# Decoder layer with state-space scan, causal latent attention and routed experts

A Trainium2 kernel in raw Bass, and a series of changes to it. Each change is traced through the code, then its result is given.

The kernel runs four batches of 512 tokens through a state-space branch, causal attention and a gated feed-forward, and scatters routed token rows into `rows_dram` for `expert_block`. `PLAN` gives each engine a list of tasks over 64 steps per phase, with offsets that let a phase work on neighbouring batches at once. Each task in `COUNT` increments its own semaphore in `S`, and `done(task, b, i)` turns a batch and an index into the count that a consumer waits for. PSUM banks are handed out by `BANK`, and the PE waits for the previous occupant's reader before it writes one again. On the DVE all normalisation statistics pass through a single buffer, `st6`, which `bn_stats` writes and `bn_aggr` reads.

## The inputs

The reference program's inputs, by name, type and shape:

~~~text
x: float32 [4, 512, 512]
ctx_1024: float32 [4, 512, 256]
L0_attn_W_to_kv: float32 [128, 512]
L0_attn_W_compress: float32 [64, 128]
L0_attn_ln_gamma: float32 [64]
L0_attn_ln_beta: float32 [64]
L0_attn_W_q_comp: float32 [64, 64]
L0_attn_W_kv_comp: float32 [128, 64]
L0_attn_W_comp2lat: float32 [128, 64]
L0_attn_W_out_res: float32 [512, 128]
L0_attn_b_out_res: float32 [512]
L0_xattn_in_proj_w: float32 [512, 256]
L0_xattn_conv_w: float32 [512, 1, 4]
L0_xattn_conv_b: float32 [512]
L0_xattn_x_proj_w: float32 [48, 512]
L0_xattn_dt_proj_w: float32 [512, 16]
L0_xattn_dt_proj_b: float32 [512]
L0_xattn_A_log: float32 [512, 16]
L0_xattn_D: float32 [512]
L0_ffn_gate_w: float32 [32, 512]
L0_ffn_gate_bias: float32 [32]
L0_ffn_w1: float32 [32, 512, 256]
L0_ffn_w2: float32 [32, 256, 512]
L0_ffn_w3: float32 [32, 512, 256]
L0_ffn_shared_gate: float32 [512, 512]
L0_ffn_shared_up: float32 [512, 512]
L0_ffn_shared_down: float32 [512, 512]
~~~

## The kernel

This version passes the check below. Parts that the changes do not touch are left out, as marked.

~~~python
from contextlib import ExitStack
import numpy as np
import concourse.bass as bass
from concourse import mybir
ALU = mybir.AluOpType
ACT = mybir.ActivationFunctionType
F32 = mybir.dt.float32
BF16 = mybir.dt.bfloat16
U32 = mybir.dt.uint32
AX_X = mybir.AxisListType.X
P = 128
B, T, D = 4, 512, 512
TT = T // P
KD = D // P
DC, DCTX, NS, RK = 64, 256, 16, 16
DI = 512
CH = DI // P
E, TOPK, G, CAP = 32, 4, 4, 128
FE, FS = 256, 512
KF = FS // P
EPS = 1e-5
NEG = -1e30
STEPS = CH * NS
NK = B * STEPS
ROW = D + 16
W_AT, E_AT, ID_AT = D, D + TOPK, D + 2 * TOPK
FAR = 1.0e6
N_DA, N_CB, N_DBU, N_H, N_HC, N_DT = 2, 2, 3, 2, 3, 7
COUNT = {
    "in_proj": 4, "x_proj": 1, "dt_proj": 4, "b_bcast": NS, "ln0_T": 4, "c_proj": 1, "c_T": 1,
    "qk": 1, "qk_rolled": 1, "v": 1, "score": 4, "p_T": 4, "pv": 4, "attn_out": 4, "y_T": 4,
    "ln2_T": 4, "logits": 1, "earlier": 1, "ffn_gate": 4, "ffn_up": 4, "ffn_down": 4,
    "c_bcast": STEPS, "state_sum": STEPS,
    "u_copy": 4, "conv_tanh": 4, "x_copy": 1, "dt_exp": 4, "ln": 1, "b_copy": NS, "ln0_T_copy": 4,
    "c_affine": 1, "v_copy": 1, "p_exp": 4, "p_T_copy": 4, "pv_copy": 4, "g_tanh": 4,
    "ln2_T_copy": 4, "logits_tanh": 1, "ffn_tanh": 4, "decay": STEPS,
    "conv": 4, "u_gate": 4, "split": 1, "e_round": 4, "dt": 4, "dtu": 4, "ln0_stats": 4,
    "ln0_norm": 4, "c_stats": 1, "c_norm": 1, "rope_cos": 1, "rope_sin": 1, "rope_add": 1,
    "score_max": 4, "x1": 4, "g_norm": 4, "g_mul": 4, "y_sum": 4, "y_gate": 4, "y_add": 4,
    "ln2_stats": 4, "ln2_norm": 4, "route": 1, "slots": 1, "ffn_silu": 4, "ffn_h": 4, "ffn_add": 4,
    "scan": STEPS, "times_c": STEPS,
    "scan_in": STEPS, "e_rest": 4, "log1p": 4, "ln0_rstd": 4, "c_rstd": 1, "x1_rstd": 1, "ln2_rstd": 1,
}
PLAN = {"pe": [], "act": [], "dve": [], "pool": []}
def _plan():
    def put(engine, step, task, i=0, off=1):
        if step >= STEPS:
            step, off = step - STEPS, off - 1
        PLAN[engine].append((step, off, task, i))
    for c in range(CH):
        put("pe", 2 * c, "in_proj", c)
# ... lines 52 to 79 left out
    for t in range(TT):
        put("dve", 10 + t // 2, "ln2_stats", t, -1)
        put("dve", 13 + t // 2, "ln2_norm", t, -1)
        put("pe", 14 + t, "ln2_T", t, -1)
        put("act", 15 + t, "ln2_T_copy", t, -1)
    put("pool", 12, "ln2_rstd", 0, -1)
    put("pe", 19, "logits", 0, -1)
    put("act", 20, "logits_tanh", 0, -1)
    put("dve", 21, "route", 0, -1)
    put("pe", 24, "earlier", 0, -1)
    put("dve", 25, "slots", 0, -1)
    for j in range(TT * TOPK):
        put("pool", 27 + 2 * j, "scatter", j, -1)
    for f in range(KF):
        put("pe", 20 + 3 * f, "ffn_gate", f, -1)
        put("pe", 21 + 3 * f, "ffn_up", f, -1)
        put("act", 21 + 3 * f, "ffn_tanh", f, -1)
        put("dve", 22 + 3 * f, "ffn_silu", f, -1)
        put("dve", 23 + 3 * f, "ffn_h", f, -1)
        put("pe", 34 + f, "ffn_down", f, -1)
        put("dve", 35 + f, "ffn_add", f, -1)
    for t in range(TT):
        put("dve", 27 + 2 * t, "ln0_stats", t)
        put("pool", 28 + 2 * t, "ln0_rstd", t)
        put("dve", 30 + 2 * t, "ln0_norm", t)
        put("pe", 31 + 2 * t, "ln0_T", t)
        put("act", 32 + 2 * t, "ln0_T_copy", t)
    put("pe", 39, "c_proj")
    put("dve", 40, "c_stats")
    put("pool", 41, "c_rstd")
    put("dve", 42, "c_norm")
    put("pe", 43, "c_T")
    put("act", 44, "c_affine")
    put("pe", 45, "qk")
    put("pe", 45, "qk_rolled")
    put("dve", 46, "rope_cos")
    put("dve", 46, "rope_sin")
    put("pe", 46, "v")
    put("act", 47, "v_copy")
    put("dve", 47, "rope_add")
    chain = [("dve", 54, "x1"), ("pe", 54, "attn_out"), ("act", 52, "pv_copy"), ("pe", 52, "pv"),
             ("act", 51, "p_T_copy"), ("pe", 50, "p_T"), ("act", 49, "p_exp"), ("dve", 49, "score_max"),
             ("pe", 48, "score")]
    for engine, step, task in chain:
        for t in range(TT):
            put(engine, step + 2 * t, task, t)
    put("pool", 63, "x1_rstd")
    for engine in PLAN:
        PLAN[engine].sort(key=lambda x: x[0])
_plan()
READER = {
    "in_proj": "u_copy", "x_proj": "x_copy", "dt_proj": "dt_exp", "b_bcast": "b_copy",
    "ln0_T": "ln0_T_copy", "c_proj": "c_norm", "c_T": "c_affine", "qk": "rope_cos",
    "qk_rolled": "rope_sin", "v": "v_copy", "score": "p_exp", "p_T": "p_T_copy", "pv": "pv_copy",
    "attn_out": "x1", "y_T": "y_add", "ln2_T": "ln2_T_copy", "logits": "logits_tanh",
    "earlier": "slots", "ffn_gate": "ffn_silu", "ffn_up": "ffn_h", "ffn_down": "ffn_add",
}
def side_work(engine, phase, step):
    return [(task, phase + off, i) for s, off, task, i in PLAN[engine]
            if s == step and 0 <= phase + off < B]
def _banks():
    rings = {True: [7], False: [5, 6]}
    held, turn, out = {}, {True: 0, False: 0}, {}
    for phase in range(-1, B + 1):
        for step in range(STEPS):
            for key in side_work("pe", phase, step):
# ... lines 146 to 149 left out
                held[bank] = key
    return out
BANK = _banks()
def decoder_layer(nc, x, ctx_t, lat_w, comp_w, qk_w, in_w, xp_w, dtp_w, chan, gate_w, token_b,
                  shared_w, expert_w, const_f, const_b, out, rows_dram):
    stack = ExitStack()
    with stack:
        def sem(name):
            return stack.enter_context(nc.semaphore(name))
        S = {task: sem(f"s_{task}") for task in COUNT}
        def done(task, b, i=0):
            return S[task], b * COUNT[task] + i + 1
        weights_in = sem("weights_in")
        shared_in = [sem(f"shared_in{i}") for i in range(2)]
# ... lines 164 to 178 left out
        with ExitStack() as first:
            def sb(name, shape, dt=F32):
                return first.enter_context(nc.sbuf_tensor(name, shape, dt))
            banks = [first.enter_context(nc.psum_tensor(f"bank{i}", [P, 512], F32)) for i in range(8)]
# ... lines 183 to 215 left out
            wout = sb("wout", [DC, D])
            base = sb("base", [P, 2, TT, D])
            rowx = sb("rowx", [P, TT, ROW])
            xT = sb("xT", [P, KD, T])
            b_all = sb("b_all", [P, NS, T])
            scan_in = sb("scan_in", [P, N_DBU, T])
# ... lines 222 to 245 left out
            probs, probsT = turn_c[:, 0:2, :], turn_c[:, 2:4, :]
            xr = sb("xr", [P, 2, T])
            ctxT = xr
            fth = sb("fth", [P, T])
            st6 = sb("st6", [P, 6])
            mv0 = sb("mv0", [P, TT, 2])
            mvc = sb("mvc", [P, TT, 2])
            mv1 = sb("mv1", [P, TT, 2])
            mv2 = sb("mv2", [P, TT, 2])
            rs0, rsc, rs1, rs2 = (sb(f"rs{i}", [P, TT]) for i in range(4))
            mhalf = sb("mhalf", [P, TT])
            nmax = sb("nmax", [P, TT])
# ... lines 258 to 270 left out
            eif = sb("eif", [P, TT * TOPK])
            hot = sb("hot", [P, TT * TOPK, E])
            prod = sb("prod", [P, TT * TOPK, E])
            chosen = sb("chosen", [P, TT, E], BF16)
            seen = sb("seen", [P, E], BF16)
            wraw = sb("wraw", [P, TT * TOPK])
            wsum = sb("wsum", [P, TT])
            pos = sb("pos", [P, TT * TOPK])
            far = sb("far", [P, TT * TOPK])
            slot = sb("slot", [P, TT * TOPK])
            slot_i = sb("slot_i", [P, TT * TOPK], U32)
            blank_row = rowx[:, 0, :]
            block = first.enter_context(nc.Block())
            @block.sync
            def _(sp):
                sp.dma_start(lat, lat_w).then_inc(weights_in, 16)
                sp.dma_start(cmp_w[:, :], comp_w).then_inc(weights_in, 16)
                sp.dma_start(inw[:, :, :], in_w).then_inc(weights_in, 16)
                sp.dma_start(xpw[:, :, :], xp_w).then_inc(weights_in, 16)
                sp.dma_start(dtw[:, :], dtp_w).then_inc(weights_in, 16)
                sp.dma_start(chn_w[:, :, :], chan).then_inc(weights_in, 16)
                sp.dma_start(cf[:, :], const_f).then_inc(consts_in, 16)
                sp.dma_start(cb16[:, :], const_b).then_inc(consts_in, 16)
                sp.dma_start(wqk[:, :], qk_w).then_inc(weights_in, 16)
                sp.dma_start(gw[:, :, :], gate_w).then_inc(weights_in, 16)
                sp.dma_start(tokb[:, :], token_b).then_inc(weights_in, 16)
                def load_ctx(b):
                    if b:
                        sp.wait_ge(*done("ln0_T", b - 1, TT - 1))
                    sp.dma_start(ctxT[:, :, :], ctx_t[b]).then_inc(ctx_in, 16)
                def load_tile(b, t):
                    if t >= 2:
                        sp.wait_ge(*done("ln0_T", b, t - 2))
                    else:
                        sp.wait_ge(*done("in_proj", b, CH - 1))
                    sp.dma_start(xr[:, t % 2, :], x[b, t]).then_inc(x_tile_in[t % 2], 16)
                def load_batch(b):
                    if b >= 2:
                        sp.wait_ge(stored, 16 * TT * (b - 1))
                    sp.dma_start(base[:, b % 2, :, :], x[b].rearrange("t p d -> p t d")).then_inc(x_batch_in[b % 2], 16)
                def load_shared(b):
                    for f in range(KF):
# ... lines 313 to 320 left out
                def store(b):
                    for t in range(TT):
                        sp.wait_ge(*done("ffn_add", b, t))
                        sp.dma_start(out[(b * TT + t) * P:(b * TT + t + 1) * P, :],
                                     base[:, b % 2, t, :]).then_inc(stored, 16)
                load_ctx(0)
                for phase in range(-1, B + 1):
# ... lines 328 to 348 left out
            def _(pool):
                own = [0]
                def settle(ins):
                    own[0] += 1
                    ins.then_inc(pool_own, 1)
                    pool.wait_ge(pool_own, own[0])
                settle(nc.gpsimd.memset(mhalf[:, :], -0.5))
                settle(nc.gpsimd.memset(upad[:, 0:3], 0.0))
                settle(nc.gpsimd.memset(gs8[:, :, :], NEG))
                settle(nc.gpsimd.memset(seen[:, :], 0.0))
                nc.gpsimd.memset(rowx[:, :, :], 0.0).then_inc(setup, 1)
                pool.wait_ge(setup, 1)
                pool.wait_ge(consts_in, 32)
                nc.gpsimd.tensor_copy(blank_row[:, ID_AT:ID_AT + 1], cf[:, at + 2 * E:at + 2 * E + 1]).then_inc(setup, 1)
                def rstd(out_, var, width, task):
                    settle(nc.gpsimd.tensor_scalar(out_, var, EPS, None, ALU.add))
                    nc.gpsimd.tensor_tensor(out_, out_, mhalf[:, 0:width], ALU.pow).then_inc(S[task], 1)
                def e_rest(b, c):
                    pool.wait_ge(*done("e_round", b, c))
                    nc.gpsimd.tensor_tensor(c4[:, c, :], e4[:, c, :], c4[:, c, :], ALU.subtract).then_inc(S["e_rest"], 1)
                def log1p(b, c):
                    pool.wait_ge(*done("ln", b))
                    pool.wait_ge(*done("e_rest", b, CH - 1))
                    nc.gpsimd.tensor_tensor(c4[:, c, :], e4[:, c, :], c4[:, c, :], ALU.add).then_inc(S["log1p"], 1)
                def ln0_rstd(b, t):
                    pool.wait_ge(*done("ln0_stats", b, t))
                    if b:
                        pool.wait_ge(*done("ln0_norm", b - 1, t))
                    rstd(rs0[:, t:t + 1], mv0[:, t, 1:2], 1, "ln0_rstd")
                def c_rstd(b, i):
                    pool.wait_ge(*done("c_stats", b))
                    rstd(rsc[:, :], mvc[:, :, 1], TT, "c_rstd")
                def x1_rstd(b, i):
                    pool.wait_ge(*done("x1", b, TT - 1))
                    rstd(rs1[:, :], mv1[:, :, 1], TT, "x1_rstd")
                def ln2_rstd(b, i):
                    pool.wait_ge(*done("ln2_stats", b, TT - 1))
                    rstd(rs2[:, :], mv2[:, :, 1], TT, "ln2_rstd")
                def scatter(b, j):
                    pool.wait_ge(*done("slots", b))
                    if b == 0 and j == 0:
                        pool.wait_ge(rows_zeroed, 32)
                    nc.gpsimd.indirect_dma_start(
                        out=rows_dram, out_offset=bass.IndirectOffsetOnAxis(ap=slot_i[:, j:j + 1], axis=0),
                        in_=rowx[:, j // TOPK, :], in_offset=None, bounds_check=E * CAP - 1,
                        oob_is_err=False).then_inc(scattered, 16)
                tasks = dict(e_rest=e_rest, log1p=log1p, ln0_rstd=ln0_rstd, c_rstd=c_rstd,
                             x1_rstd=x1_rstd, ln2_rstd=ln2_rstd, scatter=scatter)
                for phase in range(-1, B + 1):
                    for step in range(STEPS):
# ... lines 399 to 411 left out
            def _(act):
                own = [0]
                def settle(ins):
                    own[0] += 1
                    ins.then_inc(act_own, 1)
                    act.wait_ge(act_own, own[0])
                def bank(task, b, i=0):
                    act.wait_ge(*done(task, b, i))
                    return banks[BANK[(task, b, i)][0]]
                act.wait_ge(weights_in, 16 * 9)
                act.wait_ge(consts_in, 32)
                settle(nc.scalar.activation(a_neg[:, :, :], a_log, ACT.Exp))
                settle(nc.scalar.mul(a_neg[:, :, :], a_neg[:, :, :], -1.0))
                act.wait_ge(weff_psum, 1)
                nc.scalar.copy(weff[:, :, :], banks[5][:, 0:KD * DC].rearrange("p (k c) -> p k c", c=DC)).then_inc(folded, 1)
                act.wait_ge(weff_psum, 2)
                nc.scalar.copy(wout[:, :], banks[6][0:DC, :]).then_inc(folded, 1)
                def u_copy(b, c):
                    if b * CH + c:
                        act.wait_ge(S["conv"], b * CH + c)
                    nc.scalar.copy(upad[:, 3:], bank("in_proj", b, c)[:, :]).then_inc(S["u_copy"], 1)
                def conv_tanh(b, c):
                    act.wait_ge(*done("conv", b, c))
                    if c >= 2:
                        act.wait_ge(*done("u_gate", b, c - 2))
                    nc.scalar.activation(cth[:, c % 2, :], convd[:, c % 2, :], ACT.Tanh, scale=0.5).then_inc(S["conv_tanh"], 1)
                def x_copy(b, i):
                    if b:
                        act.wait_ge(*done("dt_proj", b - 1, CH - 1))
                        act.wait_ge(*done("split", b - 1))
                    nc.scalar.mul(xd[:, :], bank("x_proj", b)[0:DC, :], 0.5).then_inc(S["x_copy"], 1)
# ... lines 443 to 448 left out
                    if c == 0:
                        act.wait_ge(*done("split", b))
                    nc.scalar.activation(dt_of(b, c), z[:, :], ACT.Identity, bias=dt_b(c))
                    settle(nc.scalar.activation(e4[:, c, :], z[:, :], ACT.Abs, bias=dt_b(c)))
                    nc.scalar.activation(e4[:, c, :], e4[:, c, :], ACT.Exp, scale=-1.0).then_inc(S["dt_exp"], 1)
                def ln(b, i):
                    act.wait_ge(*done("e_rest", b, CH - 1))
                    nc.scalar.activation(e4[:, :, :], e4[:, :, :], ACT.Ln, bias=1.0).then_inc(S["ln"], 1)
                def b_copy(b, n):
                    if b:
                        act.wait_ge(S["scan_in"], b * STEPS - NS + n + 1)
                    nc.scalar.copy(b_all[:, n, :], bank("b_bcast", b, n)[:, :]).then_inc(S["b_copy"], 1)
                def ln0_T_copy(b, t):
                    if b >= 2:
                        act.wait_ge(*done("ffn_up", b - 2, KF - 1))
                    elif b == 1:
                        act.wait_ge(*done("c_proj", 0))
                    src = bank("ln0_T", b, t)[:, :].rearrange("p (k c) -> p k c", c=P)
                    nc.scalar.copy(xT[:, :, t * P:(t + 1) * P], src).then_inc(S["ln0_T_copy"], 1)
                def ln2_T_copy(b, t):
                    act.wait_ge(*done("c_proj", min(b + 1, B - 1)))
                    if b == B - 1:
                        act.wait_ge(*done("ffn_up", b - 1, KF - 1))
                    src = bank("ln2_T", b, t)[:, :].rearrange("p (k c) -> p k c", c=P)
                    nc.scalar.copy(xT[:, :, t * P:(t + 1) * P], src).then_inc(S["ln2_T_copy"], 1)
                def c_affine(b, i):
                    if b:
# ... lines 476 to 479 left out
                def v_copy(b, i):
                    act.wait_ge(*done("dt", b, CH - 1))
                    nc.scalar.copy(v_sb, bank("v", b)[:, 0:TT * DC].rearrange("p (t c) -> p t c", c=DC)).then_inc(S["v_copy"], 1)
                def p_exp(b, t):
                    act.wait_ge(*done("score_max", b, t))
# ... lines 485 to 491 left out
                def p_T_copy(b, t):
                    if t >= 2:
                        act.wait_ge(*done("pv", b, t - 2))
                    w = (t + 1) * P
                    nc.scalar.copy(probsT[:, t % 2, 0:w], bank("p_T", b, t)[:, 0:w]).then_inc(S["p_T_copy"], 1)
                def pv_copy(b, t):
                    nc.scalar.copy(oT[:, t * P:(t + 1) * P], bank("pv", b, t)[0:DC, 0:P]).then_inc(S["pv_copy"], 1)
                def g_tanh(b, c):
                    act.wait_ge(*done("g_norm", b, c))
                    if b * CH + c:
                        act.wait_ge(S["y_gate"], b * CH + c)
                    nc.scalar.activation(gt[:, :], gx[:, c, :], ACT.Tanh, scale=0.5).then_inc(S["g_tanh"], 1)
                def logits_tanh(b, i):
                    if b:
                        act.wait_ge(*done("route", b - 1))
                    src = bank("logits", b)[:, 0:TT * E].rearrange("p (t e) -> p t e", e=E)
                    nc.scalar.activation(score[:, :, :], src, ACT.Tanh, scale=0.5).then_inc(S["logits_tanh"], 1)
                def ffn_tanh(b, f):
                    if b * KF + f >= 1:
                        act.wait_ge(S["ffn_h"], b * KF + f)
                    nc.scalar.activation(fth[:, :], bank("ffn_gate", b, f)[:, :], ACT.Tanh, scale=0.5).then_inc(S["ffn_tanh"], 1)
                tasks = dict(u_copy=u_copy, conv_tanh=conv_tanh, x_copy=x_copy, dt_exp=dt_exp, ln=ln, b_copy=b_copy,
                             ln0_T_copy=ln0_T_copy, ln2_T_copy=ln2_T_copy, c_affine=c_affine, v_copy=v_copy, p_exp=p_exp,
                             p_T_copy=p_T_copy, pv_copy=pv_copy, g_tanh=g_tanh, logits_tanh=logits_tanh, ffn_tanh=ffn_tanh)
                for phase in range(-1, B + 1):
# ... lines 517 to 528 left out
            def _(dve):
                own = [0]
                def settle(ins):
                    own[0] += 1
                    ins.then_inc(dve_own, 1)
                    dve.wait_ge(dve_own, own[0])
                def bank(task, b, i=0):
                    dve.wait_ge(*done(task, b, i))
                    return banks[BANK[(task, b, i)][0]]
                V = nc.vector
                dve.wait_ge(weights_in, 16 * 9)
# ... lines 540 to 575 left out
                def e_round(b, c):
                    dve.wait_ge(*done("dt_exp", b, c))
                    if b and c == 0:
                        dve.wait_ge(*done("attn_out", b - 1, TT - 1))
                    V.tensor_scalar(c4[:, c, :], e4[:, c, :], 1.0, -1.0, ALU.add, ALU.add).then_inc(S["e_round"], 1)
                def dt(b, c):
                    dve.wait_ge(*done("log1p", b, c))
                    V.scalar_tensor_tensor(dt_of(b, c), dt_of(b, c), 0.0, c4[:, c, :], ALU.max, ALU.add).then_inc(S["dt"], 1)
                def dtu_(b, c):
                    dve.wait_ge(*done("dt", b, c))
                    if b:
                        dve.wait_ge(S["scan_in"], (b - 1) * STEPS + (c + 1) * NS)
                    V.scalar_tensor_tensor(dtu[:, c, :], u2[:, b % 2, c, :], 0.5, dt_of(b, c), ALU.mult, ALU.mult).then_inc(S["dtu"], 1)
                aggregated = []
                def stats(src, mv, task, b, i=0):
                    if aggregated:
                        dve.wait_ge(*aggregated[-1])
                    aggregated.append(done(task, b, i))
                    settle(V.bn_stats(st6[:, :], src))
                    V.bn_aggr(mv, st6[:, :]).then_inc(S[task], 1)
                def ln0_stats(b, t):
                    dve.wait_ge(x_tile_in[t % 2], 16 * ((b * TT + t) // 2 + 1))
                    stats(xr[:, t % 2, :], mv0[:, t, :], "ln0_stats", b, t)
                def ln0_norm(b, t):
                    dve.wait_ge(*done("ln0_rstd", b, t))
                    V.tensor_scalar(xr[:, t % 2, :], xr[:, t % 2, :], mv0[:, t, 0:1], rs0[:, t:t + 1],
                                    ALU.subtract, ALU.mult).then_inc(S["ln0_norm"], 1)
                def c_stats(b, i):
                    ps = bank("c_proj", b)
                    dve.wait_ge(*aggregated[-1])
                    for t in range(TT - 1):
                        settle(V.bn_stats(st6[:, :], ps[:, t * DC:(t + 1) * DC]))
                        settle(V.bn_aggr(mvc[:, t, :], st6[:, :]))
                    stats(ps[:, (TT - 1) * DC:TT * DC], mvc[:, TT - 1, :], "c_stats", b)
                def c_norm(b, i):
                    dve.wait_ge(*done("c_rstd", b))
                    dve.wait_ge(*done("dt", b, CH - 1))
                    ps = bank("c_proj", b)
                    for t in range(TT):
                        last = V.tensor_scalar(cn[:, t, :], ps[:, t * DC:(t + 1) * DC], mvc[:, t, 0:1], rsc[:, t:t + 1],
                                               ALU.subtract, ALU.mult)
                    last.then_inc(S["c_norm"], 1)
                def rope_cos(b, i):
                    dve.wait_ge(*done("log1p", b, CH - 1))
                    V.tensor_tensor(r_cos, bank("qk", b)[:, :], cos, ALU.mult).then_inc(S["rope_cos"], 1)
                def rope_sin(b, i):
                    V.tensor_tensor(r_sin, bank("qk_rolled", b)[:, :], sin, ALU.mult).then_inc(S["rope_sin"], 1)
                def rope_add(b, i):
                    dve.wait_ge(*done("rope_sin", b))
                    V.tensor_tensor(qT, r_cos[0:DC, :], r_sin[0:DC, :], ALU.add)
                    V.tensor_tensor(kT, r_cos[DC:P, :], r_sin[DC:P, :], ALU.add).then_inc(S["rope_add"], 1)
                def score_max(b, t):
                    ps = bank("score", b, t)
                    w = (t + 1) * P
                    settle(V.tensor_tensor(ps[:, t * P:w], ps[:, t * P:w], cmask, ALU.add))
                    settle(V.tensor_reduce(nmax[:, t:t + 1], ps[:, 0:w], AX_X, ALU.max))
                    V.tensor_scalar(nmax[:, t:t + 1], nmax[:, t:t + 1], -DC ** -0.5, None, ALU.mult).then_inc(S["score_max"], 1)
                def x1(b, t):
                    if t == 0:
                        dve.wait_ge(x_batch_in[b % 2], 16 * (b // 2 + 1))
                    h = base[:, b % 2, t, :]
                    settle(V.tensor_tensor(h, h, bias_out, ALU.add))
                    dve.wait_ge(*done("p_exp", b, t))
                    settle(V.reciprocal(prec[:, t:t + 1], psums[:, t:t + 1]))
                    settle(V.scalar_tensor_tensor(h, bank("attn_out", b, t)[:, :], prec[:, t:t + 1], h, ALU.mult, ALU.add))
                    if b and t == 0:
                        dve.wait_ge(*done("g_norm", b - 1, CH - 1))
                    stats(h, mv1[:, t, :], "x1", b, t)
                def g_norm(b, c):
                    dve.wait_ge(*done("x1_rstd", b))
                    if b:
                        dve.wait_ge(*done("g_mul", b - 1, c))
                    else:
                        dve.wait_ge(weff_psum, 2)
                    V.tensor_scalar(gx[:, c, :], base[:, b % 2, c, :], mv1[:, c, 0:1], rs1[:, c:c + 1],
                                    ALU.subtract, ALU.mult).then_inc(S["g_norm"], 1)
                def g_mul(b, c):
                    dve.wait_ge(*done("g_tanh", b, c))
                    V.scalar_tensor_tensor(gt[:, :], gt[:, :], 1.0, gx[:, c, :], ALU.add, ALU.mult).then_inc(S["g_mul"], 1)
                def y_sum(b, c):
                    dve.wait_ge(S["state_sum"], b * STEPS + (c + 1) * NS)
                    if b * CH + c:
                        dve.wait_ge(S["y_T"], b * CH + c)
                    V.scalar_tensor_tensor(ybuf[:, :], u2[:, b % 2, c, :], skip_d(c), y_ps[:, :], ALU.mult, ALU.add).then_inc(S["y_sum"], 1)
                def y_gate(b, c):
                    dve.wait_ge(*done("y_sum", b, c))
                    dve.wait_ge(*done("g_mul", b, c))
                    V.scalar_tensor_tensor(ybuf[:, :], ybuf[:, :], 0.5, gt[:, :], ALU.mult, ALU.mult).then_inc(S["y_gate"], 1)
                def y_add(b, c):
                    dve.wait_ge(*done("g_norm", b, CH - 1))
                    h = base[:, b % 2, :, c * P:(c + 1) * P]
                    src = bank("y_T", b, c)[:, :].rearrange("p (t c) -> p t c", c=P)
                    V.tensor_tensor(h, h, src, ALU.add).then_inc(S["y_add"], 1)
                def ln2_stats(b, t):
                    dve.wait_ge(*done("y_add", b, CH - 1))
                    stats(base[:, b % 2, t, :], mv2[:, t, :], "ln2_stats", b, t)
                def ln2_norm(b, t):
                    dve.wait_ge(*done("ln2_rstd", b))
                    if t == 0:
                        dve.wait_ge(scattered, 16 * TT * TOPK * b) if b else dve.wait_ge(rows_zeroed, 32)
                    V.tensor_scalar(rowx[:, t, 0:D], base[:, b % 2, t, :], mv2[:, t, 0:1], rs2[:, t:t + 1],
                                    ALU.subtract, ALU.mult).then_inc(S["ln2_norm"], 1)
                def route(b, i):
                    dve.wait_ge(*done("logits_tanh", b))
                    settle(V.tensor_scalar(score[:, :, :], score[:, :, :], 0.5, 0.5, ALU.mult, ALU.add))
                    settle(V.tensor_tensor(score_b[:, :, :], score[:, :, :],
                                           bias_gate.rearrange("p (a e) -> p a e", a=1).to_broadcast([P, TT, E]), ALU.add))
                    for j in range(TT * G):
# ... lines 684 to 739 left out
                def ffn_silu(b, f):
                    dve.wait_ge(*done("ffn_tanh", b, f))
                    V.scalar_tensor_tensor(fth[:, :], fth[:, :], 1.0, bank("ffn_gate", b, f)[:, :], ALU.add, ALU.mult).then_inc(S["ffn_silu"], 1)
# ... lines 743 to 750 left out
                def ffn_add(b, t):
                    h = base[:, b % 2, t, :]
                    V.tensor_tensor(h, h, bank("ffn_down", b, t)[:, :], ALU.add).then_inc(S["ffn_add"], 1)
                tasks = dict(conv=conv, u_gate=u_gate, split=split, e_round=e_round, dt=dt, dtu=dtu_, ln0_stats=ln0_stats,
                             ln0_norm=ln0_norm, c_stats=c_stats, c_norm=c_norm, rope_cos=rope_cos, rope_sin=rope_sin,
                             rope_add=rope_add, score_max=score_max, x1=x1, g_norm=g_norm, g_mul=g_mul, y_sum=y_sum,
                             y_gate=y_gate, y_add=y_add, ln2_stats=ln2_stats, ln2_norm=ln2_norm, route=route, slots=slots,
                             ffn_silu=ffn_silu, ffn_h=ffn_h, ffn_add=ffn_add)
                def times_c(k):
# ... lines 760 to 779 left out
            def _(pe):
                def bank(task, b, i=0):
                    at_, prev = BANK[(task, b, i)]
                    if prev:
                        pe.wait_ge(*done(READER[prev[0]], *prev[1:]))
                    return banks[at_]
                MM = nc.tensor.matmul
                pe.wait_ge(weights_in, 16 * 9)
# ... lines 788 to 804 left out
                def dt_proj(b, c):
                    ps = bank("dt_proj", b, c)
                    pe.wait_ge(*done("x_copy", b))
                    MM(ps[:, :], dtw[:, c * P:(c + 1) * P], xd[0:RK, :], start=True, stop=True).then_inc(S["dt_proj"], 1)
                def b_bcast(b, n):
                    ps = bank("b_bcast", b, n)
                    pe.wait_ge(*done("split", b))
                    MM(ps[:, :], pick[:, n:n + 1].to_broadcast([96, P]), bc_parts[:, b % 2, :], start=True, stop=True).then_inc(S["b_bcast"], 1)
                def turn(ps, src, task, n=KD):
                    for k in range(n):
                        last = nc.tensor.transpose(ps[:, k * P:(k + 1) * P], src(k), ident)
                    last.then_inc(S[task], 1)
                def ln0_T(b, t):
                    ps = bank("ln0_T", b, t)
                    pe.wait_ge(*done("ln0_norm", b, t))
                    turn(ps, lambda k: xr[:, t % 2, k * P:(k + 1) * P], "ln0_T")
                def c_proj(b, i):
                    ps = bank("c_proj", b)
                    pe.wait_ge(*done("ln0_T_copy", b, TT - 1))
                    for t in range(TT):
                        for k in range(KD):
                            last = MM(ps[:, t * DC:(t + 1) * DC], xT[:, k, t * P:(t + 1) * P], weff[:, k, :],
                                      start=(k == 0), stop=(k == KD - 1))
                    last.then_inc(S["c_proj"], 1)
# ... lines 829 to 834 left out
                def qk(b, i):
                    ps = bank("qk", b)
                    pe.wait_ge(*done("c_affine", b))
                    MM(ps[:, :], wqk[:, 0:P], chT, start=True, stop=True).then_inc(S["qk"], 1)
                def qk_rolled(b, i):
                    ps = bank("qk_rolled", b)
                    MM(ps[:, :], wqk[:, P:2 * P], chT, start=True, stop=True).then_inc(S["qk_rolled"], 1)
# ... lines 842 to 846 left out
                def score_(b, t):
                    ps = bank("score", b, t)
                    pe.wait_ge(*done("rope_add", b))
                    MM(ps[:, 0:(t + 1) * P], qT[:, t * P:(t + 1) * P], kT[:, 0:(t + 1) * P], start=True, stop=True).then_inc(S["score"], 1)
                def p_T(b, t):
                    ps = bank("p_T", b, t)
                    pe.wait_ge(*done("p_exp", b, t))
                    turn(ps, lambda k: probs[:, t % 2, k * P:(k + 1) * P], "p_T", t + 1)
# ... lines 855 to 861 left out
                def attn_out(b, t):
                    ps = bank("attn_out", b, t)
                    pe.wait_ge(*done("pv_copy", b, t))
                    MM(ps[:, :], oT[:, t * P:(t + 1) * P], wout[:, :], start=True, stop=True).then_inc(S["attn_out"], 1)
                def y_T(b, c):
                    ps = bank("y_T", b, c)
                    pe.wait_ge(*done("y_gate", b, c))
                    turn(ps, lambda t: ybuf[:, t * P:(t + 1) * P], "y_T", TT)
                def ln2_T(b, t):
                    ps = bank("ln2_T", b, t)
                    pe.wait_ge(*done("ln2_norm", b, t))
                    turn(ps, lambda k: rowx[:, t, k * P:(k + 1) * P], "ln2_T")
# ... lines 874 to 891 left out
                def ffn_in(which, task):
                    def run(b, f):
                        ps = bank(task, b, f)
                        pe.wait_ge(*done("ln2_T_copy", b, TT - 1))
                        pe.wait_ge(shared_in[f % 2], 16 * (b * KF // 2 + f // 2 + 1))
                        for k in range(KD):
                            last = MM(ps[:, :], shw[:, f % 2, which, k * P:(k + 1) * P], xT[:, k, :], start=(k == 0), stop=(k == KD - 1))
                        last.then_inc(S[task], 1)
                    return run
# ... lines 901 to 941 left out
N_W, N_X = 4, 2
F2 = 2 * FE
WCOLS = KD * F2 + FE // P * D
def expert_block(nc, stack, expert_w, const_f, out, rows_dram):
    def sem(name):
        return stack.enter_context(nc.semaphore(name))
# ... lines 948 to 953 left out
    def sb(name, shape, dt=F32):
        return stack.enter_context(nc.sbuf_tensor(name, shape, dt))
# ... lines 956 to 968 left out
    ps = [stack.enter_context(nc.psum_tensor(f"ex_bank{i}", [P, 512], F32)) for i in range(8)]
# ... lines 970 to 980 left out
    def _(sp):
        sp.dma_start(cid[:, 0:P], const_f[:, 0:P]).then_inc(iota_in, 16)
        sp.dma_start(cid[:, P:P + E], const_f[:, 2 * P + 2 * T:2 * P + 2 * T + E]).then_inc(iota_in, 16)
        def load(e, j, again, last):
            if again:
                sp.wait_ge(down, e - N_W + 1)
                sp.wait_ge(ids, e - N_W + 1)
            sp.dma_start(rows[:, j, :], rows_dram[bass.ts(e, CAP), :]).then_inc(r_in[j], 16)
            sp.dma_start(wts[:, j, :], expert_w[bass.ts(e, P), :]).then_inc(w_in[j], 16)
        all_experts(sp, load)
    @block.tensor
    def _(pe):
        MM = nc.tensor.matmul
        def rows_in(e, j, again):
            pe.wait_ge(r_in[j], (e - j) * (16 // N_W) + 16)
            if again or j >= N_X:
                pe.wait_ge(turned_copy, e - N_X + 1)
            for k in range(KD):
                last = nc.tensor.transpose(turn_ps[j % N_X][:, k * P:(k + 1) * P], rows[:, j, k * P:(k + 1) * P], ident)
            last.then_inc(turned, 1)
        def gate_and_up(e, j, again):
            pe.wait_ge(w_in[j], (e - j) * (16 // N_W) + 16)
            pe.wait_ge(turned_copy, e + 1)
            if again or j >= N_X:
                pe.wait_ge(h_done, e - N_X + 1)
            for k in range(KD):
                last = MM(hid_ps[j % N_X][:, :], rowsT[:, j % N_X, k * P:(k + 1) * P], wts[:, j, k * F2:(k + 1) * F2],
                          start=(k == 0), stop=(k == KD - 1))
            last.then_inc(hidden, 1)
        def run(e, j, again, last_one):
            if not last_one:
                wrap = j + 1 == N_W
                rows_in(e + 1, (j + 1) % N_W, again or wrap)
                gate_and_up(e + 1, (j + 1) % N_W, again or wrap)
            pe.wait_ge(h_done, e + 1)
            if again or j >= N_X:
                pe.wait_ge(h_turned_copy, e - N_X + 1)
            for k in range(FE // P):
                last = nc.tensor.transpose(ht_ps[j % N_X][:, k * P:(k + 1) * P], h[:, j % N_X, k * P:(k + 1) * P], ident)
            last.then_inc(h_turned, 1)
            pe.wait_ge(h_turned_copy, e + 1)
            if again or j >= N_X:
                pe.wait_ge(down_copy, e - N_X + 1)
            for k in range(FE // P):
                last = MM(down_ps[j % N_X][:, :], hT[:, j % N_X, k * P:(k + 1) * P],
                          wts[:, j, KD * F2 + k * D:KD * F2 + (k + 1) * D], start=(k == 0), stop=(k == FE // P - 1))
            last.then_inc(down, 1)
        pe.wait_ge(iota_in, 32)
        rows_in(0, 0, False)
        gate_and_up(0, 0, False)
        all_experts(pe, run)
    @block.scalar
    def _(act):
        def copy_rows(e, j, again):
            act.wait_ge(turned, e + 1)
            if again or j >= N_X:
                act.wait_ge(hidden, e - N_X + 1)
            nc.scalar.copy(rowsT[:, j % N_X, :], turn_ps[j % N_X][:, :]).then_inc(turned_copy, 1)
        def run(e, j, again, last_one):
            act.wait_ge(hidden, e + 1)
            if again or j >= N_X:
                act.wait_ge(silu_done, e - N_X + 1)
            nc.scalar.activation(th[:, j % N_X, :], hid_ps[j % N_X][:, 0:FE], ACT.Tanh, scale=0.5).then_inc(tanh_done, 1)
            if not last_one:
                copy_rows(e + 1, (j + 1) % N_W, again or j + 1 == N_W)
            act.wait_ge(h_turned, e + 1)
            if again or j >= N_X:
                act.wait_ge(down, e - N_X + 1)
            nc.scalar.copy(hT[:, j % N_X, :], ht_ps[j % N_X][:, 0:FE]).then_inc(h_turned_copy, 1)
        copy_rows(0, 0, False)
        all_experts(act, run)
    @block.vector
    def _(dve):
        V = nc.vector
        dve.wait_ge(iota_in, 32)
        def run(e, j, again, last_one):
            i = j % N_X
            dve.wait_ge(r_in[j], (e - j) * (16 // N_W) + 16)
            if again or j >= N_X:
                dve.wait_ge(h_done, e - N_X + 1)
            V.scalar_tensor_tensor(w4[:, i, :], rows[:, j, E_AT:E_AT + TOPK], iota[:, bass.ds(e, 1)],
                                   rows[:, j, W_AT:W_AT + TOPK], ALU.is_equal, ALU.mult).then_inc(picked, 1)
            dve.wait_ge(picked, e + 1)
            V.tensor_reduce(wt[:, i:i + 1], w4[:, i, :], AX_X, ALU.add).then_inc(w_done, 1)
            if again or j >= N_X:
                dve.wait_ge(added, 16 * (e - N_X + 1))
            V.tensor_copy(tok[:, i:i + 1], rows[:, j, ID_AT:ID_AT + 1]).then_inc(ids, 1)
            dve.wait_ge(tanh_done, e + 1)
            V.scalar_tensor_tensor(sl[:, i, :], th[:, i, :], 1.0, hid_ps[i][:, 0:FE], ALU.add, ALU.mult).then_inc(silu_done, 1)
            dve.wait_ge(silu_done, e + 1)
            if again or j >= N_X:
                dve.wait_ge(h_turned, e - N_X + 1)
            V.scalar_tensor_tensor(h[:, i, :], sl[:, i, :], wt[:, i:i + 1], hid_ps[i][:, FE:F2], ALU.mult, ALU.mult).then_inc(h_done, 1)
            dve.wait_ge(down, e + 1)
            V.tensor_copy(ob[:, i, :], down_ps[i][:, :]).then_inc(down_copy, 1)
        all_experts(dve, run)
    @block.gpsimd
    def _(pool):
        def run(e, j, again, last_one):
            pool.wait_ge(down_copy, e + 1)
            pool.wait_ge(ids, e + 1)
            if again or j >= 1:
                pool.wait_ge(added, 16 * e)
            nc.gpsimd.indirect_dma_start(
                out=out, out_offset=bass.IndirectOffsetOnAxis(ap=tok[:, j % N_X:j % N_X + 1], axis=0),
                in_=ob[:, j % N_X, :], in_offset=None, bounds_check=B * T + P - 1,
                compute_op=ALU.add).then_inc(added, 16)
        for e in range(E):
            run(e, e % N_W, e >= N_W, e == E - 1)
        pool.wait_ge(added, 16 * E)
def kernel(**inputs):
# ... lines 1092 to 1095 left out
    def rows(w, p=P):
        return w.reshape(-1, p, w.shape[-1]).transpose(1, 0, 2)
    def flat(parts):
        return np.concatenate([p.reshape(p.shape[0], -1) for p in parts], axis=1)
# ... lines 1100 to 1122 left out
    cos = np.tile(np.cos(angle), (4, 1))
# ... lines 1124 to 1142 left out
    args = [nc.dram_tensor(k, v.shape, mybir.dt.from_np(v.dtype), kind="ExternalInput").ap() for k, v in arrays.items()]
    out = nc.dram_tensor("out", (B * T + P, D), F32, kind="ExternalOutput").ap()
    rows_dram = nc.dram_tensor("rows_dram", (E * CAP, ROW), F32, kind="Internal").ap()
# ... lines 1146 to 1149 left out
~~~

## The check

Each version is built for the chip and then run in the instruction-level simulator with its race detector on. The run must end, and the outputs must be finite and agree with the reference within bounds. A version can fail by a data race (a PSUM bank conflict among them), a semaphore race, a deadlock, NaN or inf, wrong values, a read of memory that it has not written, or a refusal by the build. The simulator fills memory that was never written with NaN and refuses most reads of bytes that still belong to an earlier tile.

## Change 1, to the kernel above

~~~diff
--- before.py
+++ after.py
@@ -602,7 +602,6 @@
                                     ALU.subtract, ALU.mult).then_inc(S["ln0_norm"], 1)
                 def c_stats(b, i):
                     ps = bank("c_proj", b)
-                    dve.wait_ge(*aggregated[-1])
                     for t in range(TT - 1):
                         settle(V.bn_stats(st6[:, :], ps[:, t * DC:(t + 1) * DC]))
                         settle(V.bn_aggr(mvc[:, t, :], st6[:, :]))
~~~

The change removes the wait on `aggregated[-1]` that `c_stats` made before its loop of `bn_stats` and `bn_aggr`. Two things are to be checked: whether the preceding `bn_aggr` has finished reading `st6` before the first `bn_stats` of `c_stats` overwrites it, and whether the `c_proj` wait in `bank("c_proj", b)` follows from the completion of every earlier `stats` call in the DVE's order.

`PLAN` gives the DVE `ln2_stats` at steps 10 and 11, `ln0_stats` at 27, 29, 31 and 33, `c_stats` at 40 and `x1` from 54 on. The last reader of `st6` before `c_stats` of batch b is thus the `bn_aggr` of `ln0_stats(b, 3)`, which brings `S["ln0_stats"]` to 4b + 4. Pool's `ln0_rstd` waits for that count, and at step 36 the DVE's `ln0_norm(b, 3)` waits `done("ln0_rstd", b, t)`. The DVE has passed that wait when it reaches step 40, so the read is over.

`bank("c_proj", b)` waits for `S["c_proj"]` at b + 1. The PE's `c_proj` waits `done("ln0_T_copy", b, TT - 1)`, that copy waits for `ln0_T(b, 3)`, and the transposes wait `done("ln0_norm", b, t)`. Earlier calls are covered too, because `stats` still waits on `aggregated[-1]` before its own `bn_stats`, which chains every call to the one before it. Inside the loop `settle` completes all six instructions, so every write of `st6` follows a finished read.

Verdict: it passes the check.

Result: the version passed the check.

## Change 2, on top of change 1

~~~diff
--- before.py
+++ after.py
@@ -99,11 +99,11 @@
         put("pe", 34 + f, "ffn_down", f, -1)
         put("dve", 35 + f, "ffn_add", f, -1)
     for t in range(TT):
-        put("dve", 27 + 2 * t, "ln0_stats", t)
-        put("pool", 28 + 2 * t, "ln0_rstd", t)
-        put("dve", 30 + 2 * t, "ln0_norm", t)
-        put("pe", 31 + 2 * t, "ln0_T", t)
-        put("act", 32 + 2 * t, "ln0_T_copy", t)
+        put("dve", 26 + 2 * t, "ln0_stats", t)
+        put("pool", 27 + 2 * t, "ln0_rstd", t)
+        put("dve", 28 + 2 * t, "ln0_norm", t)
+        put("pe", 29 + 2 * t, "ln0_T", t)
+        put("act", 30 + 2 * t, "ln0_T_copy", t)
     put("pe", 39, "c_proj")
     put("dve", 40, "c_stats")
     put("pool", 41, "c_rstd")
@@ -280,6 +280,7 @@
             slot = sb("slot", [P, TT * TOPK])
             slot_i = sb("slot_i", [P, TT * TOPK], U32)
             blank_row = rowx[:, 0, :]
+            print("sbuf left", nc.sbuf_bytes_remaining)
             block = first.enter_context(nc.Block())
             @block.sync
             def _(sp):
@@ -360,7 +361,7 @@
                 pool.wait_ge(setup, 1)
                 pool.wait_ge(consts_in, 32)
                 nc.gpsimd.tensor_copy(blank_row[:, ID_AT:ID_AT + 1], cf[:, at + 2 * E:at + 2 * E + 1]).then_inc(setup, 1)
-                def rstd(out_, var, width, task):
+                def rstd(out_, var, width, task, b, i):
                     settle(nc.gpsimd.tensor_scalar(out_, var, EPS, None, ALU.add))
                     nc.gpsimd.tensor_tensor(out_, out_, mhalf[:, 0:width], ALU.pow).then_inc(S[task], 1)
                 def e_rest(b, c):
@@ -374,16 +375,16 @@
                     pool.wait_ge(*done("ln0_stats", b, t))
                     if b:
                         pool.wait_ge(*done("ln0_norm", b - 1, t))
-                    rstd(rs0[:, t:t + 1], mv0[:, t, 1:2], 1, "ln0_rstd")
+                    rstd(rs0[:, t:t + 1], mv0[:, t, 1:2], 1, "ln0_rstd", b, t)
                 def c_rstd(b, i):
                     pool.wait_ge(*done("c_stats", b))
-                    rstd(rsc[:, :], mvc[:, :, 1], TT, "c_rstd")
+                    rstd(rsc[:, :], mvc[:, :, 1], TT, "c_rstd", b, 0)
                 def x1_rstd(b, i):
                     pool.wait_ge(*done("x1", b, TT - 1))
-                    rstd(rs1[:, :], mv1[:, :, 1], TT, "x1_rstd")
+                    rstd(rs1[:, :], mv1[:, :, 1], TT, "x1_rstd", b, 0)
                 def ln2_rstd(b, i):
                     pool.wait_ge(*done("ln2_stats", b, TT - 1))
-                    rstd(rs2[:, :], mv2[:, :, 1], TT, "ln2_rstd")
+                    rstd(rs2[:, :], mv2[:, :, 1], TT, "ln2_rstd", b, 0)
                 def scatter(b, j):
                     pool.wait_ge(*done("slots", b))
                     if b == 0 and j == 0:
@@ -458,6 +459,11 @@
                     if b:
                         act.wait_ge(S["scan_in"], b * STEPS - NS + n + 1)
                     nc.scalar.copy(b_all[:, n, :], bank("b_bcast", b, n)[:, :]).then_inc(S["b_copy"], 1)
+                def turned(task_in, task, buffer):
+                    def run(b, t):
+                        src = bank(task_in, b, t)[:, :].rearrange("p (k c) -> p k c", c=P)
+                        nc.scalar.copy(xT[:, :, t * P:(t + 1) * P], src).then_inc(S[task], 1)
+                    return run
                 def ln0_T_copy(b, t):
                     if b >= 2:
                         act.wait_ge(*done("ffn_up", b - 2, KF - 1))
@@ -586,16 +592,12 @@
                     if b:
                         dve.wait_ge(S["scan_in"], (b - 1) * STEPS + (c + 1) * NS)
                     V.scalar_tensor_tensor(dtu[:, c, :], u2[:, b % 2, c, :], 0.5, dt_of(b, c), ALU.mult, ALU.mult).then_inc(S["dtu"], 1)
-                aggregated = []
-                def stats(src, mv, task, b, i=0):
-                    if aggregated:
-                        dve.wait_ge(*aggregated[-1])
-                    aggregated.append(done(task, b, i))
+                def stats(src, mv, task):
                     settle(V.bn_stats(st6[:, :], src))
                     V.bn_aggr(mv, st6[:, :]).then_inc(S[task], 1)
                 def ln0_stats(b, t):
                     dve.wait_ge(x_tile_in[t % 2], 16 * ((b * TT + t) // 2 + 1))
-                    stats(xr[:, t % 2, :], mv0[:, t, :], "ln0_stats", b, t)
+                    stats(xr[:, t % 2, :], mv0[:, t, :], "ln0_stats")
                 def ln0_norm(b, t):
                     dve.wait_ge(*done("ln0_rstd", b, t))
                     V.tensor_scalar(xr[:, t % 2, :], xr[:, t % 2, :], mv0[:, t, 0:1], rs0[:, t:t + 1],
@@ -605,7 +607,7 @@
                     for t in range(TT - 1):
                         settle(V.bn_stats(st6[:, :], ps[:, t * DC:(t + 1) * DC]))
                         settle(V.bn_aggr(mvc[:, t, :], st6[:, :]))
-                    stats(ps[:, (TT - 1) * DC:TT * DC], mvc[:, TT - 1, :], "c_stats", b)
+                    stats(ps[:, (TT - 1) * DC:TT * DC], mvc[:, TT - 1, :], "c_stats")
                 def c_norm(b, i):
                     dve.wait_ge(*done("c_rstd", b))
                     dve.wait_ge(*done("dt", b, CH - 1))
@@ -639,7 +641,7 @@
                     settle(V.scalar_tensor_tensor(h, bank("attn_out", b, t)[:, :], prec[:, t:t + 1], h, ALU.mult, ALU.add))
                     if b and t == 0:
                         dve.wait_ge(*done("g_norm", b - 1, CH - 1))
-                    stats(h, mv1[:, t, :], "x1", b, t)
+                    stats(h, mv1[:, t, :], "x1")
                 def g_norm(b, c):
                     dve.wait_ge(*done("x1_rstd", b))
                     if b:
@@ -667,7 +669,7 @@
                     V.tensor_tensor(h, h, src, ALU.add).then_inc(S["y_add"], 1)
                 def ln2_stats(b, t):
                     dve.wait_ge(*done("y_add", b, CH - 1))
-                    stats(base[:, b % 2, t, :], mv2[:, t, :], "ln2_stats", b, t)
+                    stats(base[:, b % 2, t, :], mv2[:, t, :], "ln2_stats")
                 def ln2_norm(b, t):
                     dve.wait_ge(*done("ln2_rstd", b))
                     if t == 0:
~~~

The change drops the `aggregated` waits from `stats`, schedules the `ln0` tasks one or two steps earlier, and adds a print, unused `rstd` parameters and an uncalled `turned`. Two things are to be checked: whether every `bn_aggr` finishes reading `st6` before the next `stats` call overwrites it, and whether `ln0_T`, `ffn_up` and `ln0_T_copy` can all advance under the waits of `BANK` and `S["ffn_up"]`.

`stats` is now `settle(V.bn_stats(st6[:, :], src))` and an unsettled `V.bn_aggr(mv, st6[:, :])`. Some callers bring their own order: `ln0_norm(b, t)` sorts ahead of `ln0_stats(b, t + 1)` at step 28 + 2t and waits for `ln0_rstd`, `c_stats` waits for `c_proj`, and `x1` settles three instructions first. `ln2_stats` sits at `10 + t // 2`, so t = 0 and t = 1 are neighbours at step 10. Its one wait, `done("y_add", b, CH - 1)`, is a count of 4 for batch 0, which t = 0 has already passed.

The `bn_stats` of t = 1 therefore writes `st6` with no wait on the `bn_aggr` of t = 0 that reads it. The Trainium skill's VectorE page calls the drain between operations a start-to-start gap and no fence, so queue order is not completion.

`ffn_up` has offset -1, so its batch 0 runs in phase 1 at steps 21 to 30, and `ln0_T_copy` waits on it only from b = 2, at steps 30 to 36 of that phase. Step 10 of phase 1 comes first: the race on `st6` decides.

Verdict: it fails with a data race.

Result: the version failed with a data race.

~~~text
RaceCondition: Single-core race (core 0)
WRITE(st6) without proper synchronization with prior op READ(st6) which is DVE instruction #391, but this WRITE is only synchronized with DVE instructions through #390.
Prior Instruction I-3848 : DVE BNStatsAggregate wait:S[dve_own]>=117 out=[dt.float32@mv2_set:[[8, 128], [1, 2]]] in=[dt.float32@st6_set:[[6, 128], [1, 6]]]  update:S[s_ln2_stats]++1
Current Instruction I-3850 : DVE BNStats wait:S[s_y_add]>=4 out=[dt.float32@st6_set:[[6, 128], [1, 6]]] in=[dt.float32@base_set+512:[[4096, 128], [1, 512]]]  update:S[dve_own]++1
~~~

## Change 3, to the kernel above

This one passes the check and is taken as given; later changes start from it.

~~~diff
--- before.py
+++ after.py
@@ -458,6 +458,11 @@
                     if b:
                         act.wait_ge(S["scan_in"], b * STEPS - NS + n + 1)
                     nc.scalar.copy(b_all[:, n, :], bank("b_bcast", b, n)[:, :]).then_inc(S["b_copy"], 1)
+                def turned(task_in, task, buffer):
+                    def run(b, t):
+                        src = bank(task_in, b, t)[:, :].rearrange("p (k c) -> p k c", c=P)
+                        nc.scalar.copy(xT[:, :, t * P:(t + 1) * P], src).then_inc(S[task], 1)
+                    return run
                 def ln0_T_copy(b, t):
                     if b >= 2:
                         act.wait_ge(*done("ffn_up", b - 2, KF - 1))
~~~

## Change 4, on top of change 3

~~~diff
--- before.py
+++ after.py
@@ -280,6 +280,7 @@
             slot = sb("slot", [P, TT * TOPK])
             slot_i = sb("slot_i", [P, TT * TOPK], U32)
             blank_row = rowx[:, 0, :]
+            print("sbuf left", nc.sbuf_bytes_remaining)
             block = first.enter_context(nc.Block())
             @block.sync
             def _(sp):
@@ -360,7 +361,7 @@
                 pool.wait_ge(setup, 1)
                 pool.wait_ge(consts_in, 32)
                 nc.gpsimd.tensor_copy(blank_row[:, ID_AT:ID_AT + 1], cf[:, at + 2 * E:at + 2 * E + 1]).then_inc(setup, 1)
-                def rstd(out_, var, width, task):
+                def rstd(out_, var, width, task, b, i):
                     settle(nc.gpsimd.tensor_scalar(out_, var, EPS, None, ALU.add))
                     nc.gpsimd.tensor_tensor(out_, out_, mhalf[:, 0:width], ALU.pow).then_inc(S[task], 1)
                 def e_rest(b, c):
@@ -374,16 +375,16 @@
                     pool.wait_ge(*done("ln0_stats", b, t))
                     if b:
                         pool.wait_ge(*done("ln0_norm", b - 1, t))
-                    rstd(rs0[:, t:t + 1], mv0[:, t, 1:2], 1, "ln0_rstd")
+                    rstd(rs0[:, t:t + 1], mv0[:, t, 1:2], 1, "ln0_rstd", b, t)
                 def c_rstd(b, i):
                     pool.wait_ge(*done("c_stats", b))
-                    rstd(rsc[:, :], mvc[:, :, 1], TT, "c_rstd")
+                    rstd(rsc[:, :], mvc[:, :, 1], TT, "c_rstd", b, 0)
                 def x1_rstd(b, i):
                     pool.wait_ge(*done("x1", b, TT - 1))
-                    rstd(rs1[:, :], mv1[:, :, 1], TT, "x1_rstd")
+                    rstd(rs1[:, :], mv1[:, :, 1], TT, "x1_rstd", b, 0)
                 def ln2_rstd(b, i):
                     pool.wait_ge(*done("ln2_stats", b, TT - 1))
-                    rstd(rs2[:, :], mv2[:, :, 1], TT, "ln2_rstd")
+                    rstd(rs2[:, :], mv2[:, :, 1], TT, "ln2_rstd", b, 0)
                 def scatter(b, j):
                     pool.wait_ge(*done("slots", b))
                     if b == 0 and j == 0:
@@ -607,7 +608,6 @@
                                     ALU.subtract, ALU.mult).then_inc(S["ln0_norm"], 1)
                 def c_stats(b, i):
                     ps = bank("c_proj", b)
-                    dve.wait_ge(*aggregated[-1])
                     for t in range(TT - 1):
                         settle(V.bn_stats(st6[:, :], ps[:, t * DC:(t + 1) * DC]))
                         settle(V.bn_aggr(mvc[:, t, :], st6[:, :]))
~~~

The change prints the remaining SBUF bytes, gives `rstd` two more parameters that its body does not use, and removes the `aggregated[-1]` wait from `c_stats`. Two things are to be checked: whether all four callers of `rstd` match its new signature and issue the same instructions, and whether the last `bn_aggr` before `c_stats` has finished reading `st6` when `c_stats` first writes it.

`rstd(out_, var, width, task, b, i)` takes six arguments. `ln0_rstd` passes `b, t` at the end, and `c_rstd`, `x1_rstd` and `ln2_rstd` pass `b, 0`, so all four calls bind. The body still issues a settled `tensor_scalar` that adds `EPS` and a `tensor_tensor` with `ALU.pow` that increments `S[task]` by 1. Pool's instructions and counts stay the same, and the print only reads a number while the program is built.

In `c_stats` the first write of `st6` is the `bn_stats` of t = 0, at step 40. The `bn_aggr` before it in the DVE's order belongs to `ln0_stats(b, 3)`, at step 33. Pool's `ln0_rstd(b, 3)` starts after `S["ln0_stats"]` reaches 4b + 4, and the DVE waits for its result in `ln0_norm(b, 3)` at step 36. That wait lies between the read and the write and proves the read complete. The three looped pairs are settled on `dve_own`, and the closing `stats` call waits for a count already reached, so no overwrite is unordered.

Verdict: it passes the check.

Result: the version passed the check.
